# A change to a kernel

A Trainium2 kernel in raw Bass. Each change is traced through the code before it is run; then its result is given, and at the end why.

## The inputs

From the reference program:

~~~python
kernel_name = 'mk_recurrent_d4_jaxref_r8_51d1ce'
~~~

The reference program's inputs, by name, type and shape:

~~~text
L0_attn_x: float32 [16, 256, 128]
L0_attn_mask: bool [256, 256]
L0_attn_Wq: float32 [128, 128]
L0_attn_Wk: float32 [128, 128]
L0_attn_Wv: float32 [128, 128]
L0_attn_Wout: float32 [128, 128]
L0_ffn_Win: float32 [128, 64]
L0_ffn_bin_: float32 [64]
L0_ffn_W1: float32 [64, 16]
L0_ffn_b1: float32 [64, 16]
L0_ffn_W2: float32 [64, 16]
L0_ffn_b2: float32 [64]
L0_ffn_Wout: float32 [64, 128]
L0_ffn_bout: float32 [128]
L1_attn_W_q: float32 [128, 128]
L1_attn_b_q: float32 [128]
L1_attn_W_k: float32 [128, 128]
L1_attn_b_k: float32 [128]
L1_attn_W_v: float32 [128, 128]
L1_attn_b_v: float32 [128]
L1_attn_W_o: float32 [128, 128]
L1_attn_b_o: float32 [128]
L1_ffn_Ws: float32 [8, 128]
L1_ffn_bs: float32 [8]
L1_ffn_W1: float32 [8, 128, 128]
L1_ffn_b1: float32 [8, 128]
L1_ffn_W2: float32 [8, 128, 128]
L1_ffn_b2: float32 [8, 128]
L2_attn_ln_g: float32 [128]
L2_attn_ln_b: float32 [128]
L2_attn_W_in: float32 [128, 512]
L2_attn_conv_w: float32 [256, 1, 4]
L2_attn_conv_b: float32 [256]
L2_attn_W_xp: float32 [256, 40]
L2_attn_W_dt: float32 [8, 256]
L2_attn_dt_bias: float32 [256]
L2_attn_A_log: float32 [256, 16]
L2_attn_D_skip: float32 [256]
L2_attn_W_out: float32 [256, 128]
L2_ffn_Wr: float32 [128, 16]
L2_ffn_br: float32 [16]
L2_ffn_W1: float32 [16, 128, 512]
L2_ffn_b1: float32 [16, 512]
L2_ffn_W2: float32 [16, 512, 128]
L2_ffn_b2: float32 [16, 128]
L3_attn_Wq: float32 [128, 128]
L3_attn_bq: float32 [128]
L3_attn_Wk: float32 [128, 128]
L3_attn_bk: float32 [128]
L3_attn_Wv: float32 [128, 128]
L3_attn_bv: float32 [128]
L3_attn_Wg: float32 [128, 1]
L3_attn_bg: float32 [1]
L3_ffn_wqkv: float32 [2, 128, 1536]
L3_ffn_q_scale: float32 [2, 64]
L3_ffn_k_scale: float32 [2, 64]
L3_ffn_wo: float32 [2, 512, 128]
L3_ffn_ln_g: float32 [2, 128]
L3_ffn_ln_b: float32 [2, 128]
L3_ffn_w1: float32 [2, 128, 682]
L3_ffn_b1: float32 [2, 682]
L3_ffn_w2: float32 [2, 341, 128]
L3_ffn_b2: float32 [2, 128]
~~~

## The kernel

This version passes the check below. Parts that the changes do not touch are left out, as marked.

~~~python
# ... lines 1 to 7 stand in the diff
ALU = mybir.AluOpType
ACT = mybir.ActivationFunctionType
AX = mybir.AxisListType
D = 128
SEQ = 256
NB = 2
T = NB * SEQ
TT = T // 128
NH, DH = 16, 8
NG = 4
E1 = 8
E2, HID2 = 16, 512
DI, NS, DTR, TAPS = 256, 16, 8, 4
DEPTH, LH, LD, WIN = 2, 8, 64, 64
# ... lines 22 to 29 stand in the diff
        out[name] = (at, width)
        at += width
    return out, at
# ... lines 33 to 38 left out
W1 = [("q", 128), ("kv", 256), ("o", 128), ("bq", 1), ("bkv", 256), ("bo", 1), ("s", E1), ("bs", E1),
      ("w1", E1 * 128), ("b1", E1), ("w2", E1 * 128), ("b2", 128)]
W2 = [("g", 1), ("b", 1), ("win", 2 * 2 * 128), ("conv", 2 * TAPS), ("cb", 2), ("xp", 2 * (DTR + 2 * NS)), ("dt", DI),
# ... lines 42 to 53 stand in the diff
    def __call__(self, ins):
        self.n += 1
        ins.then_inc(self.sem, 1)
# ... lines 57 to 69 stand in the diff
            nc.gpsimd.sem_clear(range(start, a + 1))
            start = b
    nc.all_engine_barrier(sem_only=True)
LN_SEMS = "ln_mean ln_centred ln_square ln_var ln_rstd xn_ready "
GATE_SEMS = "gate_log gate_arg gate_sigmoid "
LINKS = "act_link dve_link pool_link "
def ln_tensor(nc, pe, s, c, src, PB, n=0):
# ... lines 77 to 79 left out
def ln_scalar(nc, act, s, c, PB, link, n=0):
    act.wait_ge(s.ln_centred, n + 1)
    nc.scalar.activation(c.lnsq[:], c.lnc[:], ACT.Square).then_inc(s.ln_square, 1)
# ... lines 83 to 94 stand in the diff
    nc.scalar.activation(c.ga[:], c.ga[:], ACT.Ln, bias=c.one).then_inc(s.gate_log, 1)
    act.wait_ge(s.gate_arg, 1)
    nc.scalar.activation(c.gb[:], c.gb[:], ACT.Exp).then_inc(s.gate_sigmoid, 1)
def gate_vector(nc, dve, s, c, link):
    dve.wait_ge(s.gate_log, 1)
    nc.vector.scalar_tensor_tensor(out=c.gb[:], in0=c.Y[:], scalar=0.0, in1=c.ga[:],
                                   op0=ALU.min, op1=ALU.subtract).then_inc(s.gate_arg, 1)
    link(nc.vector.tensor_tensor(c.lnc[:], c.S[:], c.Y[:], ALU.mult))
# ... lines 103 to 119 stand in the diff
    for g in range(NG):
        nc.tensor.matmul(PB[:, 4 + g, :], w.k[:, g * 128:(g + 1) * 128], c.XN[:], start=True, stop=True).then_inc(s.k_ready, 1)
    pe.wait_ge(s.q_copied, 1)
    for t in range(TT):
        last = nc.tensor.matmul(PB[:, 0, t * 128:(t + 1) * 128], c.XN[:, t * 128:(t + 1) * 128], w.v,
                                start=True, stop=True)
    last.then_inc(s.v_ready, 1)
# ... lines 127 to 219 stand in the diff
    vp = PB[:, 0, :].rearrange("p (a c) -> p a c", c=DH)
    if masked:
# ... lines 222 to 224 left out
        last.then_inc(s.v_copied, 1)
    else:
# ... lines 227 to 323 stand in the diff
           "routeT_copied keep_ready hid_ready hid_done ffn_ready y_ready count_ready count_taken yT_ready saved ")
# ... lines 325 to 331 stand in the diff
            @block.tensor
            def _(pe):
# ... lines 334 to 395 left out
                for t in range(TT):
                    last = nc.tensor.transpose(PB[:, 0, t * 128:(t + 1) * 128], c.Y[:, t * 128:(t + 1) * 128], c.ident)
                last.then_inc(s.yT_ready, 1)
# ... lines 399 to 404 stand in the diff
                act.wait_ge(s.q_ready, 1)
                nc.scalar.activation(b.QF[:], PB[:, 1, :], ACT.Relu, bias=w.bq).then_inc(s.qf_relu, 1)
# ... lines 407 to 411 left out
                for e in range(E1):
                    act.wait_ge(s.hid_ready, e + 1)
                    if e >= 2:
                        act.wait_ge(s.ffn_ready, e - 1)
                    nc.scalar.activation(b.H[:, e % 2, :], PB[:, 4 + e % 2, :], ACT.Relu, bias=w.b1[:, e:e + 1]).then_inc(s.hid_done, 1)
# ... lines 417 to 423 stand in the diff
                link(nc.vector.tensor_reduce(b.M1[:], b.LO[:], AX.X, ALU.max))
                nc.vector.tensor_tensor(b.LO[:], b.LO[:], b.M1[:].unsqueeze(2).broadcast_to([128, TT, E1]),
                                        ALU.subtract).then_inc(s.logits_shifted, 1)
# ... lines 427 to 456 left out
                nc.vector.tensor_tensor(r.base[:], r.base[:], PB[:, 1, TT * E1:TT * E1 + E1], ALU.add).then_inc(s.count_taken, 1)
                link(nc.vector.tensor_tensor(b.WK[:], b.WK[:], b.OH[:], ALU.mult))
                nc.vector.tensor_reduce(r.rank[:, bass.ts(it, TT)], b.WK[:], AX.X, ALU.add)
# ... lines 460 to 466 stand in the diff
                nc.vector.tensor_scalar(c.S[:], PB[:, 1, :], w.bo, None, ALU.add).then_inc(s.att_done, 1)
# ... lines 468 to 513 left out
def layer2(nc, c, w, wf, PB):
    with ExitStack() as ctx:
# ... lines 516 to 526 left out
        with nc.Block() as block:
# ... lines 528 to 594 left out
                last.then_inc(s.mamba_ready, 1)
# ... lines 596 to 601 stand in the diff
                nc.scalar.activation(b.EX[:], b.LO[:], ACT.Exp).then_inc(s.route_exp, 1)
                for k in range(2):
                    act.wait_ge(s.xz_ready, 3 + k)
                    nc.scalar.activation(b.ZS[:, k, :], PB[:, 2 + k, :], ACT.Silu).then_inc(s.silu_z, 1)
# ... lines 606 to 619 stand in the diff
                    act.wait_ge(s.ffn_ready, HTILES * (e + 1))
# ... lines 621 to 646 left out
                gate_scalar(nc, act, s, c, link)
# ... lines 648 to 656 stand in the diff
                rank = c.rank16.unsqueeze(1).broadcast_to([128, TT, E2])
# ... lines 658 to 748 left out
            def _(pool):
# ... lines 750 to 762 left out
                for n in range(NS):
# ... lines 764 to 772 left out
                    if n:
# ... lines 774 to 777 left out
                            last.then_inc(s.y_summed, 1)
# ... lines 779 to 792 stand in the diff
            def _(pe):
                ln_tensor(nc, pe, s, c, c.X[:], PB)
                pe.wait_ge(s.xn_ready, 1)
                nc.tensor.matmul(PB[:, 2, :], w.grow, c.XN[:], start=True, stop=True)
# ... lines 797 to 819 stand in the diff
                act.wait_ge(s.gi_ready, 1)
# ... lines 821 to 833 stand in the diff
                dve.wait_ge(s.gate_raw, 1)
                dve.wait_ge(s.gate_exp, 1)
# ... lines 836 to 840 left out
                for t in range(TT):
# ... lines 842 to 849 left out
                    last = nc.vector.tensor_scalar(b.PQ[:, t, :], b.T1[:], 1e-32, None, ALU.max)
# ... lines 851 to 865 stand in the diff
            "out_ready layer_done ")
NW = SEQ // WIN
NT = LI // 128
FT = [(0, 128), (128, 128), (256, HIDL - 256)]
def layer3_ffn(nc, c, ws, PB):
# ... lines 871 to 877 stand in the diff
        with nc.Block() as block:
            @block.tensor
            def _(pe):
                for l in range(DEPTH):
# ... lines 882 to 884 left out
                    for u in range(U + 1):
# ... lines 886 to 889 left out
                        if u < NB * 3:
                            sq, o = divmod(u, 3)
# ... lines 892 to 909 left out
                    for m in range(A + 3):
                        if m < A:
                            hp, sq = divmod(m, NB)
                            if m >= 2:
                                pe.wait_ge(s.win_shifted, a0 + m - 1)
                            for win in range(NW):
                                q0 = sq * SEQ + win * WIN
                                k0 = q0 - WIN if win else q0
# ... lines 918 to 934 left out
                        if 0 <= v < A:
                            hp, sq = divmod(v, NB)
# ... lines 937 to 961 left out
                    for i, (f0, fn) in enumerate(FT):
                        pe.wait_ge(s.hid_ready, 3 * l + i + 1)
                        last = nc.tensor.matmul(PB[:, 0, :], w.w2[0:fn, i * 128:(i + 1) * 128], b.HH[0:fn, i, :], start=i == 0, stop=i == 2)
                    last.then_inc(s.out_ready, 1)
# ... lines 966 to 971 stand in the diff
                        if u < U:
# ... lines 973 to 978 left out
                        if u < NB * 3:
                            sq, o = divmod(u, 3)
# ... lines 981 to 989 left out
                    for m in range(A + 4):
# ... lines 991 to 1002 left out
                        if 0 <= v and v % NB == NB - 1:
                            hp = v // NB
# ... lines 1005 to 1008 left out
                            nc.scalar.activation(b.RG[:, hp % 2, :], b.LG[:], ACT.Exp, scale=-1.0).then_inc(s.ctx_recip, 1)
                            act.wait_ge(s.ctx_recip, l * NT + hp + 1)
                    ln_scalar(nc, act, s, c, PB, link, l)
# ... lines 1012 to 1017 stand in the diff
            def _(dve):
# ... lines 1019 to 1025 left out
                for l in range(DEPTH):
# ... lines 1027 to 1054 left out
                    for m in range(A + 5):
                        if m < A:
# ... lines 1057 to 1061 left out
                            nc.vector.tensor_tensor(b.SH[:, m % 2, :].rearrange("p (w k) -> p w k", k=128), pw,
                                                    b.MX[:].unsqueeze(2).broadcast_to([128, NW, 128]), ALU.subtract).then_inc(s.win_shifted, 1)
                            dve.wait_ge(s.win_shifted, a0 + m + 1)
                        v = m - 5
# ... lines 1066 to 1077 stand in the diff
                        dve.wait_ge(s.val_ready, 3 * l + i + 1)
                        nc.vector.scalar_tensor_tensor(out=b.HH[0:fn, i, :], in0=PB[0:fn, 5 + i, :], scalar=w.ba[0:fn, i:i + 1],
                                                       in1=b.G[0:fn, i, :], op0=ALU.add, op1=ALU.mult).then_inc(s.hid_ready, 1)
# ... lines 1081 to 1100 left out
def network(nc, x, consts, w0, w1, w2, w2f, w3, w3f, out, layers):
    tokens = x.shape[0]
    chunks = tokens // T
    with ExitStack() as ctx:
        def sb(name, parts):
            return ctx.enter_context(nc.sbuf_tensor(name, [128, columns(parts)[1]], F32))
        pieces = [("consts", CONSTS, consts), ("w0s", W0, w0), ("w1s", W1, w1), ("w2s", W2, w2), ("w3s", W3, w3), ("w3fs", W3F, w3f)]
# ... lines 1108 to 1121 stand in the diff
            with nc.Block() as block:
# ... lines 1123 to 1135 left out
                def _(dve):
# ... lines 1137 to 1139 left out
                    w1 = v0.w1.rearrange("p (m h) -> p m h", h=16)
                    nc.vector.tensor_tensor(w1, w1, win, ALU.mult)
                    w2 = v0.w2.rearrange("p (i d) -> p i d", d=128)
# ... lines 1143 to 1156 left out
        x_mid = nc.dram_tensor("x_mid", (chunks * 128, T), F32, kind="Internal").ap()
# ... lines 1158 to 1164 stand in the diff
            with nc.Block() as block:
# ... lines 1166 to 1189 left out
        with nc.Fori(0, chunks) as it:
            with ExitStack() as io:
                s = semaphores(nc, io, GATE_SEMS + "x_loaded s_loaded y_loaded yT_ready y_ready act_link dve_link ")
                with nc.Block() as block:
# ... lines 1194 to 1199 left out
                    def _(pe):
                        pe.wait_ge(s.y_loaded, 16)
                        for t in range(TT):
                            last = nc.tensor.transpose(PB[:, 0, t * 128:(t + 1) * 128], c.XI0[:, t, :], c.ident)
# ... lines 1204 to 1209 stand in the diff
                    def _(dve):
                        dve.wait_ge(s.yT_ready, 1)
                        nc.vector.tensor_copy(c.Y[:], PB[:, 0, :]).then_inc(s.y_ready, 1)
# ... lines 1213 to 1240 left out
def constants():
# ... lines 1242 to 1268 left out
    base = (half + f(0.4 * LD)) / f(1.4 * LD)
    scale = base[None, :] ** ((t - SEQ // 2) / f(WIN // 2))[:, None]
# ... lines 1271 to 1290 left out
def pack(parts, arrays):
    at, width = columns(parts)
# ... lines 1293 to 1300 left out
def layouts(i):
# ... lines 1302 to 1304 left out
    w0 = dict(q=heads_apart(i["L0_attn_Wq"]), k=heads_apart(i["L0_attn_Wk"]), v=i["L0_attn_Wv"], out=out0,
              w1=rep(i["L0_ffn_W1"].reshape(-1)), win=i["L0_ffn_Win"],
# ... lines 1307 to 1310 left out
    w1 = dict(q=i["L1_attn_W_q"].T, kv=np.concatenate([i["L1_attn_W_k"].T, i["L1_attn_W_v"].T], 1), o=i["L1_attn_W_o"].T,
              bq=i["L1_attn_b_q"][:, None], bkv=rep(np.concatenate([i["L1_attn_b_k"], i["L1_attn_b_v"]])),
              bo=i["L1_attn_b_o"][:, None], s=i["L1_ffn_Ws"].T, bs=rep(i["L1_ffn_bs"]), w1=side(i["L1_ffn_W1"]),
              b1=i["L1_ffn_b1"].T, w2=side(i["L1_ffn_W2"]), b2=i["L1_ffn_b2"])
    halves = lambda a: side(a.reshape(2, 128, -1))
    w2 = dict(g=i["L2_attn_ln_g"][:, None], b=i["L2_attn_ln_b"][:, None], win=i["L2_attn_W_in"],
              conv=halves(i["L2_attn_conv_w"]), cb=cols(i["L2_attn_conv_b"]), xp=halves(i["L2_attn_W_xp"]), dt=i["L2_attn_W_dt"],
              dtb=cols(i["L2_attn_dt_bias"]), alog=halves(i["L2_attn_A_log"]), dskip=cols(i["L2_attn_D_skip"]),
              out=halves(i["L2_attn_W_out"]), r=i["L2_ffn_Wr"], br=rep(i["L2_ffn_br"]), b1=cols(i["L2_ffn_b1"]), b2=i["L2_ffn_b2"].T)
# ... lines 1320 to 1350 left out
~~~

## The check

Each version is built for the chip and then run in the instruction-level simulator with its race detector on. The run must end, and the outputs must be finite and agree with the reference within bounds. A version can fail by a data race, a semaphore race, a deadlock, NaN or inf, wrong values, a read of memory that it has not written, or a refusal by the build. The simulator fills memory that was never written with NaN and refuses most reads of bytes that still belong to an earlier tile.

## Change 1, to the kernel above

~~~diff
--- before.py
+++ after.py
@@ -1,7 +1,7 @@
 import concourse.bass as bass
 from concourse import mybir
 from contextlib import ExitStack
-from types import SimpleNamespace
+from collections import namedtuple
 import numpy as np
 F32 = mybir.dt.float32
 BF16 = mybir.dt.bfloat16
@@ -22,8 +22,12 @@
 LI = LH * LD
 HIDL = int(D * 4 * 2 / 3)
 BIG = 3.0e38
+EXP_LN = "natural_log_exp_and_others"
+LN = "natural_log"
 PEN_SCALE = 1.0e16
 NORM_SCALE = float(2 ** 16)
+def record(**fields):
+    return namedtuple("Record", list(fields))(**fields)
 def columns(parts):
     at, out = 0, {}
     for name, width in parts:
@@ -42,12 +46,12 @@
       ("dtb", 2), ("alog", 2 * NS), ("dskip", 2), ("out", 2 * 128), ("r", E2), ("br", E2), ("b1", E2 * 4), ("b2", E2)]
 W2F = [("w1", E2 * HID2), ("w2", E2 * 4 * 128)]
 W3 = [("q", 512), ("k", 512), ("v", 128), ("bq", 4), ("bk", 4), ("bv", 128), ("gcol", 1), ("grow", 128), ("bg", 1)]
-W3F = [("qkv", 3 * LI), ("qs", 1), ("ks", 1), ("o", 4 * 128), ("lg", 1), ("lb", 1), ("wa", HIDL), ("wg", HIDL),
+W3F_LAYER = [("qkv", 3 * LI), ("qs", 1), ("ks", 1), ("o", 4 * 128), ("lg", 1), ("lb", 1), ("wa", HIDL), ("wg", HIDL),
        ("ba", 3), ("bgl", 3), ("w2", 3 * 128), ("b2", 1)]
-W3F = [(f"{n}{l}", w) for l in range(DEPTH) for n, w in W3F]
+W3F = [(f"{n}{l}", w) for l in range(DEPTH) for n, w in W3F_LAYER]
 def view(tensor, parts):
     at, _ = columns(parts)
-    return SimpleNamespace(**{n: tensor[:, a:a + w] for n, (a, w) in at.items()})
+    return record(**{n: tensor[:, a:a + w] for n, (a, w) in at.items()})
 class Link:
     def __init__(self, eng, sem):
         self.eng, self.sem, self.n = eng, sem, 0
@@ -57,13 +61,13 @@
         self.eng.wait_ge(self.sem, self.n)
         return ins
 def semaphores(nc, ctx, names):
-    return SimpleNamespace(**{n: ctx.enter_context(nc.semaphore(n)) for n in names.split()})
+    return record(**{n: ctx.enter_context(nc.semaphore(n)) for n in names.split()})
 def buffers(nc, ctx, tag, **shapes):
-    return SimpleNamespace(**{n: ctx.enter_context(nc.sbuf_tensor(f"{tag}_{n}", [128, *s[:-1]] if s[-1] is BF16 else [128, *s],
+    return record(**{n: ctx.enter_context(nc.sbuf_tensor(f"{tag}_{n}", [128, *s[:-1]] if s[-1] is BF16 else [128, *s],
                                                                   BF16 if s[-1] is BF16 else F32))
                               for n, s in shapes.items()})
 def clear(nc, s):
-    nums = sorted(x.num for x in s.__dict__.values())
+    nums = sorted({x.num for x in s})
     start = nums[0]
     for a, b in zip(nums, nums[1:] + [None]):
         if b != a + 1:
@@ -83,12 +87,19 @@
     act.wait_ge(s.ln_var, n + 1)
     link(nc.scalar.activation(c.lnr[:], PB[:, 1, :], ACT.Ln, bias=c.eps))
     nc.scalar.activation(c.lnr[:], c.lnr[:], ACT.Exp, scale=-0.5).then_inc(s.ln_rstd, 1)
-def ln_vector(nc, dve, s, c, src, dst, PB, n=0):
+def ln_vector(nc, dve, s, c, src, dst, PB, link, n=0):
     dve.wait_ge(s.ln_mean, n + 1)
     nc.vector.tensor_tensor(c.lnc[:], src, PB[:, 0, :], ALU.subtract).then_inc(s.ln_centred, 1)
     dve.wait_ge(s.ln_centred, n + 1)
     dve.wait_ge(s.ln_rstd, n + 1)
-    return nc.vector.tensor_tensor(dst, c.lnc[:], c.lnr[:], ALU.mult)
+    link(nc.vector.tensor_tensor(c.lnt[:], c.lnr[:], c.lnr[:], ALU.mult))
+    link(nc.vector.scalar_tensor_tensor(out=c.lnt[:], in0=PB[:, 1, :], scalar=c.eps, in1=c.lnt[:], op0=ALU.add, op1=ALU.mult))
+    link(nc.vector.scalar_tensor_tensor(out=c.lnt[:], in0=c.lnt[:], scalar=-3.0, in1=c.lnr[:], op0=ALU.add, op1=ALU.mult))
+    return nc.vector.scalar_tensor_tensor(out=dst, in0=c.lnc[:], scalar=-0.5, in1=c.lnt[:], op0=ALU.mult, op1=ALU.mult)
+def divide(nc, dst, num, den, recip, tmp, link):
+    link(nc.vector.tensor_tensor(tmp, den, recip, ALU.mult))
+    link(nc.vector.scalar_tensor_tensor(out=tmp, in0=tmp, scalar=-2.0, in1=recip, op0=ALU.add, op1=ALU.mult))
+    return nc.vector.scalar_tensor_tensor(out=dst, in0=num, scalar=-1.0, in1=tmp, op0=ALU.mult, op1=ALU.mult)
 def gate_scalar(nc, act, s, c, link):
     link(nc.scalar.activation(c.ga[:], c.Y[:], ACT.Abs))
     link(nc.scalar.activation(c.ga[:], c.ga[:], ACT.Exp, scale=-1.0))
@@ -103,17 +114,25 @@
     dve.wait_ge(s.gate_sigmoid, 1)
     link(nc.vector.tensor_tensor(c.lnc[:], c.lnc[:], c.gb[:], ALU.mult))
     link(nc.vector.tensor_tensor(c.X[:], c.X[:], c.lnc[:], ALU.add))
-ATT_SEMS = ("q_ready k_ready v_ready q_copied k_copied v_copied scores_ready max_taken maxT_ready shifted "
-            "scoresT_ready exp_done probs_ready ctx_ready ctx_copied den_ready den_taken recip_ready "
+ATT_SEMS = ("scores_read q_ready k_ready v_ready q_copied k_copied v_copied scores_ready scores_masked max_taken exp_done "
+            "probT_ready probT_copied ctx_ready ctx_copied den_ready den_logged den_taken recip_ready "
             "ctx_scaled att_ready att_done zeroed ")
-UNITS = 16
-LAG_T, LAG_C, LAG_V, LAG_O, LAG_D = 5, 6, 7, 10, 11
+UNITS = NH * NB
+GU = UNITS // NG
+LAG_T, LAG_P, LAG_V, LAG_O, LAG_D = 4, 5, 7, GU + 6, GU + 9
+STEPS = UNITS - GU + LAG_D + 1
+SBANKS, TBANKS = 4, 2
+BUFS = 4
+TBUFS = 3
 def unit(m):
-    return m // 4, m % 4 // 2, m % 2
+    return m // GU, m % GU // 4, m % 4
+def group_at(i, lag):
+    g, r = divmod(i - lag, GU)
+    return g if r == 0 and 0 <= g < NG else None
 def att_buffers(nc, ctx, tag, **more):
-    return buffers(nc, ctx, tag, QP=[NG, T], KP=[NG, T], VT=[TT, NH, 32], MP=[TT, NG, 4, 32], PT=[2, 2, 2, SEQ],
-                   OS=[NG, T], LG=[T], RG=[2, T], Z=[NG, T], **more)
-def att_tensor(nc, pe, s, c, w, b, PB, w_out):
+    return buffers(nc, ctx, tag, QP=[NG, T], KP=[NG, T], VT=[TT, NH, 32], MX=[BUFS, 2], PP=[BUFS, 2, SEQ], PT=[BUFS, 2, SEQ],
+                   OS=[2, T], LG=[T], RG=[2, T], DT=[T], Z=[NG, T], **more)
+def att_tensor(nc, pe, s, c, w, b, PB, w_out, fill=None):
     pe.wait_ge(s.xn_ready, 1)
     for g in range(NG):
         nc.tensor.matmul(PB[:, g, :], w.q[:, g * 128:(g + 1) * 128], c.XN[:], start=True, stop=True).then_inc(s.q_ready, 1)
@@ -127,93 +146,102 @@
     pe.wait_ge(s.q_copied, NG)
     pe.wait_ge(s.k_copied, NG)
     pe.wait_ge(s.v_copied, 1)
-    for n in range(UNITS + LAG_D - 3):
-        if n < UNITS:
-            g, sq, jp = unit(n)
-            if n:
-                pe.wait_ge(s.max_taken, n)
-            for j in (2 * jp, 2 * jp + 1):
+    for i in range(STEPS):
+        if i < UNITS and i % 2 == 0:
+            if i + 2 > SBANKS:
+                pe.wait_ge(s.scores_read, i + 2 - SBANKS)
+            for qt in range(2):
+                for u in (i, i + 1):
+                    g, sq, j = unit(u)
+                    q0 = sq * SEQ + qt * 128
+                    last = nc.tensor.matmul(PB[:, u % SBANKS, qt * SEQ:(qt + 1) * SEQ], b.QP[32 * j:32 * j + 32, g, q0:q0 + 128],
+                                            b.KP[32 * j:32 * j + 32, g, sq * SEQ:(sq + 1) * SEQ], start=True, stop=True)
+            last.then_inc(s.scores_ready, 2)
+        m = i - LAG_T
+        if 0 <= m < UNITS:
+            pe.wait_ge(s.exp_done, m + 1)
+            if m >= TBANKS:
+                pe.wait_ge(s.probT_copied, m - TBANKS + 1)
+            for kt in range(2):
                 for qt in range(2):
-                    q0 = sq * SEQ + qt * 128
-                    last = nc.tensor.matmul(PB[:, j % 2, qt * SEQ:(qt + 1) * SEQ], b.QP[32 * j:32 * j + 32, g, q0:q0 + 128],
-                                            b.KP[32 * j:32 * j + 32, g, sq * SEQ:(sq + 1) * SEQ], start=True, stop=True)
-            last.then_inc(s.scores_ready, 1)
-        g, r = divmod(n - LAG_T, 4)
-        if r == 0 and 0 <= g < NG:
-            pe.wait_ge(s.max_taken, 4 * g + 4)
-            if g >= 2:
-                pe.wait_ge(s.den_taken, g - 1)
-            for t in range(TT):
-                last = nc.tensor.transpose(PB[:, 6, t * 128:(t + 1) * 128],
-                                           b.MP[:, t, g, :, :].rearrange("p j c -> p (j c)"), c.ident)
-            last.then_inc(s.maxT_ready, 1)
-        m = n - LAG_C
-        if 0 <= m < UNITS:
-            g, sq, jp = unit(m)
-            if m % 4 == 0:
-                pe.wait_ge(s.shifted, g + 1)
-            if m >= 2:
-                pe.wait_ge(s.exp_done, m - 1)
+                    last = nc.tensor.transpose(PB[:, SBANKS + m % TBANKS, kt * SEQ + qt * 128:kt * SEQ + qt * 128 + 128],
+                                               b.PP[:, m % BUFS, qt, kt * 128:(kt + 1) * 128], c.ident)
+            last.then_inc(s.probT_ready, 1)
+        m = i - LAG_V
+        if 0 <= m < UNITS and m % 2 == 0:
+            pe.wait_ge(s.probT_copied, m + 2)
+            if m % GU == 0 and m:
+                pe.wait_ge(s.ctx_copied, m // GU)
             for kt in range(2):
-                for j in (2 * jp, 2 * jp + 1):
-                    k0 = sq * SEQ + kt * 128
-                    last = nc.tensor.matmul(PB[:, 2 + 2 * (m % 2) + j % 2, kt * SEQ:(kt + 1) * SEQ],
-                                            b.KP[32 * j:32 * j + 32, g, k0:k0 + 128],
-                                            b.QP[32 * j:32 * j + 32, g, sq * SEQ:(sq + 1) * SEQ], start=True, stop=True)
-            last.then_inc(s.scoresT_ready, 1)
-        m = n - LAG_V
-        if 0 <= m < UNITS:
-            g, sq, jp = unit(m)
-            pe.wait_ge(s.probs_ready, m + 1)
-            if m % 4 == 0 and g:
-                pe.wait_ge(s.ctx_copied, g)
-            for kt in range(2):
-                for j in (2 * jp, 2 * jp + 1):
+                for u in (m, m + 1):
+                    g, sq, j = unit(u)
                     last = nc.tensor.matmul(PB[32 * j:32 * j + 32, 7, sq * SEQ:(sq + 1) * SEQ],
-                                            b.VT[:, 2 * sq + kt, 4 * g + j, :], b.PT[:, m % 2, j % 2, kt, :],
+                                            b.VT[:, 2 * sq + kt, 4 * g + j, :], b.PT[:, u % BUFS, kt, :],
                                             start=kt == 0, stop=kt == 1, tile_position=(0, 32 * j))
-            last.then_inc(s.ctx_ready, 1)
-        g, r = divmod(n - LAG_D, 4)
-        if r == 0 and 0 <= g < NG:
+            last.then_inc(s.ctx_ready, 2)
+        g = group_at(i, LAG_D)
+        if g is not None:
             pe.wait_ge(s.ctx_copied, g + 1)
-            pe.wait_ge(s.shifted, min(NG, g + 2))
-            nc.tensor.matmul(PB[:, 6, :], c.sumsel, b.OS[:, g, :], start=True, stop=True).then_inc(s.den_ready, 1)
+            if g:
+                pe.wait_ge(s.den_taken, g)
+            nc.tensor.matmul(PB[:, 6, :], c.sumsel, b.OS[:, g % 2, :], start=True, stop=True).then_inc(s.den_ready, 1)
+        if fill and i >= UNITS + LAG_T:
+            fill(i - UNITS - LAG_T)
+    if fill:
+        for k in range(STEPS - UNITS - LAG_T, 9):
+            fill(k)
     for g in range(NG):
         pe.wait_ge(s.ctx_scaled, g + 1)
         last = nc.tensor.matmul(PB[:, 0, :], w_out[:, g * 128:(g + 1) * 128], b.Z[:, g, :], start=g == 0, stop=g == NG - 1)
     last.then_inc(s.att_ready, 1)
-def att_scalar(nc, act, s, c, b, PB, link, bias, masked):
+def att_scalar(nc, act, s, c, b, PB, link, bias, masked, fill=None):
     for g in range(NG):
         act.wait_ge(s.q_ready, g + 1)
         nc.scalar.activation(b.QP[:, g, :], PB[:, g, :], ACT.Identity, scale=float(DH) ** -0.5,
                              bias=bias[:, g:g + 1] if masked else 0.0).then_inc(s.q_copied, 1)
-    for n in range(LAG_C, UNITS + LAG_D - 3):
-        m = n - LAG_C
-        if m < UNITS:
-            act.wait_ge(s.scoresT_ready, m + 1)
-            if m >= 2:
-                act.wait_ge(s.ctx_ready, m - 1)
-            k = 2 + 2 * (m % 2)
-            nc.scalar.activation(b.PT[:, m % 2].rearrange("p j k q -> p (j k q)"),
-                                 PB[:, k:k + 2, :].rearrange("p j q -> p (j q)"), ACT.Exp).then_inc(s.exp_done, 1)
-        g, r = divmod(n - LAG_O, 4)
-        if r == 0 and 0 <= g < NG:
-            act.wait_ge(s.ctx_ready, 4 * g + 4)
-            nc.scalar.activation(b.OS[:, g, :], PB[:, 7, :], ACT.Copy).then_inc(s.ctx_copied, 1)
-        g, r = divmod(n - LAG_D, 4)
-        if r == 0 and 0 <= g < NG:
+    for i in range(STEPS):
+        if i < UNITS:
+            act.wait_ge(s.max_taken, i + 1)
+            if i >= BUFS:
+                act.wait_ge(s.probT_ready, i - BUFS + 1)
+            for qt in range(2):
+                src = b.TS[:, i % TBUFS, qt, :] if masked else PB[:, i % SBANKS, qt * SEQ:(qt + 1) * SEQ]
+                last = nc.scalar.activation(b.PP[:, i % BUFS, qt, :], src, ACT.Exp, scale=-1.0, bias=b.MX[:, i % BUFS, qt:qt + 1])
+            last.then_inc(s.exp_done, 1)
+        m = i - LAG_P
+        if masked and 0 <= m < UNITS:
+            act.wait_ge(s.probT_ready, m + 1)
+            if m >= BUFS:
+                act.wait_ge(s.ctx_ready, m - BUFS + 1)
+            nc.scalar.activation(b.PT[:, m % BUFS].rearrange("p k q -> p (k q)"), PB[:, SBANKS + m % TBANKS, :],
+                                 ACT.Copy).then_inc(s.probT_copied, 1)
+        g = group_at(i, LAG_O)
+        if g is not None:
+            act.wait_ge(s.ctx_ready, GU * (g + 1))
+            if g >= 2:
+                act.wait_ge(s.ctx_scaled, g - 1)
+            nc.scalar.activation(b.OS[:, g % 2, :], PB[:, 7, :], ACT.Copy).then_inc(s.ctx_copied, 1)
+        g = group_at(i, LAG_D)
+        if g is not None:
             act.wait_ge(s.den_ready, g + 1)
-            nc.scalar.activation(b.LG[:], PB[:, 6, :], ACT.Ln).then_inc(s.den_taken, 1)
-            act.wait_ge(s.den_taken, g + 1)
+            nc.scalar.activation(b.LG[:], PB[:, 6, :], ACT.Ln).then_inc(s.den_logged, 1)
+            act.wait_ge(s.den_logged, g + 1)
             if g >= 2:
                 act.wait_ge(s.ctx_scaled, g - 1)
             nc.scalar.activation(b.RG[:, g % 2, :], b.LG[:], ACT.Exp, scale=-1.0).then_inc(s.recip_ready, 1)
             act.wait_ge(s.recip_ready, g + 1)
+        if fill and i >= UNITS + LAG_T:
+            fill(i - UNITS - LAG_T)
+    if fill:
+        for k in range(STEPS - UNITS - LAG_T, 9):
+            fill(k)
 def att_vector(nc, dve, s, c, w, b, PB, link, masked):
     for g in range(NG):
         dve.wait_ge(s.k_ready, g + 1)
-        kb = w.bk[:, g:g + 1] if masked else c.kone
-        nc.vector.tensor_scalar(b.KP[:, g, :], PB[:, 4 + g, :], kb, None, ALU.add).then_inc(s.k_copied, 1)
+        if masked:
+            nc.vector.tensor_scalar(b.KP[:, g, :], PB[:, 4 + g, :], w.bk[:, g:g + 1], -1.0, ALU.add, ALU.mult).then_inc(s.k_copied, 1)
+        else:
+            nc.vector.tensor_scalar(b.KP[:, g, :], PB[:, 4 + g, :], -1.0, None, ALU.mult).then_inc(s.k_copied, 1)
     dve.wait_ge(s.zeroed, 1)
     dve.wait_ge(s.v_ready, 1)
     vt = b.VT[:].rearrange("p t h c -> p (t h) c")[:, :, 0:DH]
@@ -227,97 +255,93 @@
         nc.vector.tensor_copy(vt, vp).then_inc(s.v_copied, 1)
     if masked:
         dve.wait_ge(s.logpen_ready, 1)
-    for n in range(UNITS + 2):
-        if n < UNITS:
-            g, sq, jp = unit(n)
-            dve.wait_ge(s.scores_ready, n + 1)
-            out = b.MP[:, 2 * sq:2 * sq + 2, g, 2 * jp:2 * jp + 2, DH].rearrange("p t j -> p j t")
-            src = PB[:, 0:2, :].rearrange("p j (t k) -> p j t k", k=SEQ)
+    for i in range(STEPS + 1):
+        if i < UNITS:
+            g, sq, j = unit(i)
+            dve.wait_ge(s.scores_ready, i + 1)
+            src = PB[:, i % SBANKS, :].rearrange("p (t k) -> p t k", k=SEQ)
             if masked:
-                for j in range(2):
-                    last = nc.vector.tensor_tensor(b.TS[:, j, :], PB[:, j, :],
-                                                   b.LP[:, 2 * sq:2 * sq + 2, :].rearrange("p t k -> p (t k)"), ALU.add)
-                link(last)
-                src = b.TS[:].rearrange("p j (t k) -> p j t k", k=SEQ)
-            nc.vector.tensor_reduce(out, src, AX.X, ALU.max).then_inc(s.max_taken, 1)
-            dve.wait_ge(s.max_taken, n + 1)
-        g, r = divmod(n - LAG_T, 4)
-        if r == 0 and 0 <= g < NG:
-            dve.wait_ge(s.maxT_ready, g + 1)
-            nc.vector.tensor_tensor(b.QP[:, g, :], b.QP[:, g, :], PB[:, 6, :], ALU.subtract).then_inc(s.shifted, 1)
-def att_gpsimd(nc, pool, s, c, b, link, masked):
+                if i >= TBUFS:
+                    dve.wait_ge(s.exp_done, i - TBUFS + 1)
+                nc.vector.tensor_tensor(b.TS[:, i % TBUFS], src, b.LP[:, 2 * sq:2 * sq + 2, :], ALU.subtract).then_inc(s.scores_masked, 1)
+                dve.wait_ge(s.scores_masked, i + 1)
+                src = b.TS[:, i % TBUFS]
+            nc.vector.tensor_reduce(b.MX[:, i % BUFS, :], src, AX.X, ALU.min).then_inc(s.max_taken, 1)
+        m = i - LAG_P
+        if not masked and 0 <= m < UNITS:
+            dve.wait_ge(s.probT_ready, m + 1)
+            if m >= BUFS:
+                dve.wait_ge(s.ctx_ready, m - BUFS + 1)
+            nc.vector.tensor_copy(b.PT[:, m % BUFS].rearrange("p k q -> p (k q)"),
+                                  PB[:, SBANKS + m % TBANKS, :]).then_inc(s.probT_copied, 1)
+        g = group_at(i, LAG_D + 1)
+        if g is not None:
+            dve.wait_ge(s.recip_ready, g + 1)
+            r, dt = b.RG[:, g % 2, :], b.DT[:]
+            nc.vector.tensor_tensor(dt, PB[:, 6, :], r, ALU.mult).then_inc(s.den_taken, 1)
+            dve.wait_ge(s.den_taken, g + 1)
+            link(nc.vector.scalar_tensor_tensor(out=dt, in0=dt, scalar=-2.0, in1=r, op0=ALU.add, op1=ALU.mult))
+            nc.vector.scalar_tensor_tensor(out=b.Z[:, g, :], in0=b.OS[:, g % 2, :], scalar=-1.0, in1=dt,
+                                           op0=ALU.mult, op1=ALU.mult).then_inc(s.ctx_scaled, 1)
+            dve.wait_ge(s.ctx_scaled, g + 1)
+def att_gpsimd(nc, pool, s, b, link):
     link(nc.gpsimd.memset(b.VT[:], 0.0))
-    link(nc.gpsimd.memset(b.MP[:], 0.0))
     nc.gpsimd.memset(b.VT[:, :, :, DH:DH + 1].rearrange("p t h c -> p (t h) c"), 1.0).then_inc(s.zeroed, 1)
-    for n in range(LAG_C, UNITS + LAG_D - 3):
-        m = n - LAG_C
-        if masked and m < UNITS:
-            g, sq, jp = unit(m)
-            pool.wait_ge(s.exp_done, m + 1)
-            pt = b.PT[:, m % 2].rearrange("p j k q -> p j (k q)")
-            pen = b.PEN[:, 2 * sq:2 * sq + 2, :].rearrange("p k q -> p (k q)")
-            if m == 0:
-                pool.wait_ge(s.penT_copied, 1)
-            for j in range(2):
-                last = nc.gpsimd.tensor_tensor(pt[:, j, :], pt[:, j, :], pen, ALU.mult)
-            last.then_inc(s.probs_masked, 1)
-        g, r = divmod(n - LAG_D, 4)
-        if r == 0 and 0 <= g < NG:
-            pool.wait_ge(s.recip_ready, g + 1)
-            nc.gpsimd.tensor_tensor(b.Z[:, g, :], b.OS[:, g, :], b.RG[:, g % 2, :], ALU.mult).then_inc(s.ctx_scaled, 1)
-L0_SEMS = LN_SEMS + ATT_SEMS.replace("probs_ready ", "") + GATE_SEMS + LINKS + "hid_ready hid_done ffn_ready y_ready "
+L0_SEMS = LN_SEMS + ATT_SEMS + GATE_SEMS + LINKS + "hid_ready hid_done ffn_ready y_ready "
 def layer0(nc, c, w, PB):
     with ExitStack() as ctx:
         s = semaphores(nc, ctx, L0_SEMS)
-        clear_set = SimpleNamespace(**s.__dict__)
-        s.probs_ready = s.exp_done
+        s = s._replace(scores_read=s.exp_done)
         b = att_buffers(nc, ctx, "l0", H=[2, T])
         with nc.Block() as block:
             @block.tensor
             def _(pe):
                 ln_tensor(nc, pe, s, c, c.X[:], PB)
-                att_tensor(nc, pe, s, c, w, b, PB, w.out)
-                for i in range(9):
+                def hidden_layer(i):
+                    if i > 8:
+                        return
                     if i < 8:
                         if i >= 2:
                             pe.wait_ge(s.hid_done, i - 1)
-                        nc.tensor.matmul(PB[:, 1 + i % 2, :], w.w1[:, i * 128:(i + 1) * 128], c.XN[:],
+                        else:
+                            pe.wait_ge(s.exp_done, UNITS)
+                        nc.tensor.matmul(PB[:, 2 + i % 2, :], w.w1[:, i * 128:(i + 1) * 128], c.XN[:],
                                          start=True, stop=True).then_inc(s.hid_ready, 1)
                     if i:
                         pe.wait_ge(s.hid_done, i)
-                        last = nc.tensor.matmul(PB[:, 3, :], w.w2[:, (i - 1) * 128:i * 128], b.H[:, (i - 1) % 2, :],
-                                                start=i == 1, stop=i == 8)
-                        if i < 8:
-                            last.then_inc(s.ffn_ready, 1)
-                last.then_inc(s.ffn_ready, 1)
+                        nc.tensor.matmul(PB[:, 1, :], w.w2[:, (i - 1) * 128:i * 128], b.H[:, (i - 1) % 2, :],
+                                         start=i == 1, stop=i == 8).then_inc(s.ffn_ready, 1)
+                att_tensor(nc, pe, s, c, w, b, PB, w.out, hidden_layer)
             @block.scalar
             def _(act):
                 link = Link(act, s.act_link)
+                act.preload_act_table_set(EXP_LN)
                 ln_scalar(nc, act, s, c, PB, link)
-                att_scalar(nc, act, s, c, b, PB, link, None, False)
-                for i in range(8):
-                    act.wait_ge(s.hid_ready, i + 1)
-                    if i >= 2:
-                        act.wait_ge(s.ffn_ready, i - 1)
-                    nc.scalar.activation(b.H[:, i % 2, :], PB[:, 1 + i % 2, :], ACT.Relu, bias=w.b1c[:, i:i + 1]).then_inc(s.hid_done, 1)
+                def hidden_layer(i):
+                    if i < 8:
+                        act.wait_ge(s.hid_ready, i + 1)
+                        if i >= 2:
+                            act.wait_ge(s.ffn_ready, i - 1)
+                        nc.scalar.activation(b.H[:, i % 2, :], PB[:, 2 + i % 2, :], ACT.Relu, bias=w.b1c[:, i:i + 1]).then_inc(s.hid_done, 1)
+                att_scalar(nc, act, s, c, b, PB, link, None, False, hidden_layer)
                 act.wait_ge(s.y_ready, 1)
                 gate_scalar(nc, act, s, c, link)
             @block.vector
             def _(dve):
                 link = Link(dve, s.dve_link)
-                ln_vector(nc, dve, s, c, c.X[:], c.XN[:], PB).then_inc(s.xn_ready, 1)
+                ln_vector(nc, dve, s, c, c.X[:], c.XN[:], PB, link).then_inc(s.xn_ready, 1)
                 att_vector(nc, dve, s, c, w, b, PB, link, False)
                 dve.wait_ge(s.att_ready, 1)
                 dve.wait_ge(s.xn_ready, 1)
                 link(nc.vector.tensor_tensor(c.S[:], PB[:, 0, :], c.XN[:], ALU.add))
                 dve.wait_ge(s.ffn_ready, 8)
-                nc.vector.tensor_scalar(c.Y[:], PB[:, 3, :], w.bout, None, ALU.add).then_inc(s.y_ready, 1)
+                nc.vector.tensor_scalar(c.Y[:], PB[:, 1, :], w.bout, None, ALU.add).then_inc(s.y_ready, 1)
                 dve.wait_ge(s.y_ready, 1)
                 gate_vector(nc, dve, s, c, link)
             @block.gpsimd
             def _(pool):
-                att_gpsimd(nc, pool, s, c, b, Link(pool, s.pool_link), False)
-        clear(nc, clear_set)
+                att_gpsimd(nc, pool, s, b, Link(pool, s.pool_link))
+        clear(nc, s)
 L1_SEMS = (LN_SEMS + LINKS + "q_ready qf_relu qf_ready kv_ready kv_biased kf_ready kvsum_ready "
            "kvsum_masked num_ready den_ready recip_ready ctx_scaled att_ready att_done ones_set "
            "logits_ready logits_shifted route_exp pmax_ready route_ready pmaxT_ready routeT_ready xp_ready "
@@ -325,7 +349,7 @@
 def layer1(nc, c, w, r, it, x_mid, s_mid, PB):
     with ExitStack() as ctx:
         s = semaphores(nc, ctx, L1_SEMS)
-        b = buffers(nc, ctx, "l1", QF=[T], KV=[TT, 257], KM=[NB, 128], KS=[NB, 128], RG=[T], LG=[T], CT=[T],
+        b = buffers(nc, ctx, "l1", QF=[T], KV=[TT, 257], KM=[NB, 128], KS=[NB, 128], RG=[T], LG=[T], CT=[T], DN=[T],
                     LO=[TT, E1], EX=[TT, E1], OH=[TT, E1], WK=[TT, E1], M1=[TT], SM=[TT], PX=[TT, 128],
                     XP=[T], OT=[T], PEN=[T, BF16], H=[2, T])
         with nc.Block() as block:
@@ -399,6 +423,7 @@
             @block.scalar
             def _(act):
                 link = Link(act, s.act_link)
+                act.preload_act_table_set(EXP_LN)
                 ln_scalar(nc, act, s, c, PB, link)
                 act.wait_ge(s.logits_shifted, 1)
                 nc.scalar.activation(b.EX[:], b.LO[:], ACT.Exp).then_inc(s.route_exp, 1)
@@ -417,7 +442,7 @@
             @block.vector
             def _(dve):
                 link = Link(dve, s.dve_link)
-                ln_vector(nc, dve, s, c, c.X[:], c.XN[:], PB).then_inc(s.xn_ready, 1)
+                ln_vector(nc, dve, s, c, c.X[:], c.XN[:], PB, link).then_inc(s.xn_ready, 1)
                 dve.wait_ge(s.logits_ready, 1)
                 link(nc.vector.tensor_tensor(b.LO[:], PB[:, 0, 0:TT * E1].rearrange("p (t e) -> p t e", e=E1),
                                              w.bs.unsqueeze(1).broadcast_to([128, TT, E1]), ALU.add))
@@ -460,7 +485,8 @@
                 nc.vector.tensor_copy(r.route[:, bass.ts(it, TT), :], b.OH[:])
                 dve.wait_ge(s.recip_ready, 1)
                 dve.wait_ge(s.num_ready, 1)
-                nc.vector.tensor_tensor(b.CT[:], PB[:, 6, :], b.RG[:], ALU.mult).then_inc(s.ctx_scaled, 1)
+                link(nc.vector.tensor_scalar(b.DN[:], PB[:, 7, :], c.aeps, None, ALU.add))
+                divide(nc, b.CT[:], PB[:, 6, :], b.DN[:], b.RG[:], b.LG[:], link).then_inc(s.ctx_scaled, 1)
                 dve.wait_ge(s.att_ready, 1)
                 dve.wait_ge(s.ffn_ready, E1 + 1)
                 nc.vector.tensor_copy(c.Y[:], PB[:, 3, :]).then_inc(s.y_ready, 1)
@@ -596,6 +622,7 @@
             @block.scalar
             def _(act):
                 link = Link(act, s.act_link)
+                act.preload_act_table_set(EXP_LN)
                 ln_scalar(nc, act, s, c, PB, link)
                 ln_scalar(nc, act, s, c, PB, link, 1)
                 act.wait_ge(s.logits_shifted, 1)
@@ -606,14 +633,17 @@
                 for k in range(2):
                     act.wait_ge(s.conv_done, k + 1)
                     nc.scalar.activation(b.XC[:, k, :], b.XC[:, k, :], ACT.Silu).then_inc(s.silu_x, 1)
+                act.preload_act_table_set(EXP_LN)
                 act.wait_ge(s.xd_ready, 1)
                 nc.scalar.activation(b.DTL[0:DTR, :], PB[0:DTR, 5, :], ACT.Copy).then_inc(s.dtl_copied, 1)
                 nc.scalar.activation(b.BC[0:32, :], PB[0:32, 6, :], ACT.Copy).then_inc(s.bc_copied, 1)
                 act.wait_ge(s.dt_raw, 1)
                 link(nc.scalar.activation(b.EE[:], b.DL[:], ACT.Abs))
                 nc.scalar.activation(b.EE[:], b.EE[:], ACT.Exp, scale=-1.0).then_inc(s.dt_exp, 1)
+                act.preload_act_table_set(LN)
                 act.wait_ge(s.dt_u, 1)
                 nc.scalar.activation(b.DU[:], b.UU[:], ACT.Ln).then_inc(s.dt_log, 1)
+                act.preload_act_table_set(EXP_LN)
                 act.wait_ge(s.delta_ready, 1)
                 act.wait_ge(s.pads_set, 1)
                 def bank_out(e):
@@ -648,9 +678,9 @@
             @block.vector
             def _(dve):
                 link = Link(dve, s.dve_link)
-                ln_vector(nc, dve, s, c, c.X[:], c.XN[:], PB).then_inc(s.xn_ready, 1)
+                ln_vector(nc, dve, s, c, c.X[:], c.XN[:], PB, link).then_inc(s.xn_ready, 1)
                 dve.wait_ge(s.xn_ready, 1)
-                link(ln_vector(nc, dve, s, c, c.XN[:], b.XM[:], PB, 1))
+                link(ln_vector(nc, dve, s, c, c.XN[:], b.XM[:], PB, link, 1))
                 nc.vector.tensor_scalar(b.XM[:], b.XM[:], w.g, w.b, ALU.mult, ALU.add).then_inc(s.xm_ready, 1)
                 dve.wait_ge(s.logits_ready, 1)
                 spread = lambda x, k: x.unsqueeze(2).broadcast_to([128, TT, k])
@@ -779,14 +809,13 @@
                         add_bank(n - 1)
                 add_bank(E2 - 1)
         clear(nc, s)
-L3_SEMS = (LN_SEMS + ATT_SEMS + LINKS + "probs_masked logpen_ready penT_copied gate_ready gate_raw gate_exp gate_u "
-           "gi_ready penq_ready penT_ready ")
+L3_SEMS = (LN_SEMS + ATT_SEMS + LINKS + "logpen_ready gate_ready gate_raw gate_exp gate_u "
+           "gi_ready penq_ready ")
 def layer3_attention(nc, c, w, PB):
     with ExitStack() as ctx:
         s = semaphores(nc, ctx, L3_SEMS)
-        clear_set = SimpleNamespace(**s.__dict__)
-        s.probs_ready = s.probs_masked
-        b = att_buffers(nc, ctx, "l3", TS=[2, T], LP=[TT, SEQ], PEN=[TT, SEQ], PQ=[TT, SEQ], T1=[SEQ], T2=[SEQ], GA=[T + TT],
+        s = s._replace(scores_read=s.scores_masked)
+        b = att_buffers(nc, ctx, "l3", TS=[TBUFS, 2, SEQ], LP=[TT, SEQ], PQ=[TT, SEQ], T1=[SEQ], T2=[SEQ], GA=[T + TT],
                         GU=[T + TT], GJ=[T], NJ=[T], GI=[TT], AI=[TT], PI=[TT])
         with nc.Block() as block:
             @block.tensor
@@ -797,23 +826,18 @@
                 for t in range(TT):
                     last = nc.tensor.matmul(PB[:, 3, t:t + 1], c.XN[:, t * 128:(t + 1) * 128], w.gcol, start=True, stop=True)
                 last.then_inc(s.gate_ready, 1)
-                pe.wait_ge(s.penq_ready, 1)
-                for sq in range(NB):
-                    for kt in range(2):
-                        for qt in range(2):
-                            last = nc.tensor.transpose(PB[:, sq, kt * SEQ + qt * 128:kt * SEQ + qt * 128 + 128],
-                                                       b.PQ[:, 2 * sq + qt, kt * 128:(kt + 1) * 128], c.ident)
-                last.then_inc(s.penT_ready, 1)
-                pe.wait_ge(s.penT_copied, 1)
                 att_tensor(nc, pe, s, c, w, b, PB, c.unpad)
             @block.scalar
             def _(act):
                 link = Link(act, s.act_link)
+                act.preload_act_table_set(EXP_LN)
                 ln_scalar(nc, act, s, c, PB, link)
                 act.wait_ge(s.gate_raw, 1)
                 link(nc.scalar.activation(b.GU[:], b.GA[:], ACT.Abs))
                 link(nc.scalar.activation(b.GU[:], b.GU[:], ACT.Exp, scale=-1.0))
+                act.preload_act_table_set(LN)
                 nc.scalar.activation(b.GU[:], b.GU[:], ACT.Ln, bias=c.one).then_inc(s.gate_exp, 1)
+                act.preload_act_table_set(EXP_LN)
                 act.wait_ge(s.gate_u, 1)
                 link(nc.scalar.activation(b.GJ[:], b.GU[:, 0:T], ACT.Exp))
                 nc.scalar.activation(b.GI[:], b.GU[:, T:T + TT], ACT.Exp).then_inc(s.gi_ready, 1)
@@ -821,13 +845,15 @@
                 link(nc.scalar.activation(b.PI[:], b.GI[:], ACT.Exp, scale=-float(np.log(SEQ - 2)), bias=c.pow))
                 act.sem_inc(s.gi_ready, 1)
                 act.wait_ge(s.penq_ready, 1)
+                act.preload_act_table_set(LN)
                 link(nc.scalar.activation(b.LP[:], b.PQ[:], ACT.Ln, scale=PEN_SCALE))
+                act.preload_act_table_set(EXP_LN)
                 nc.scalar.activation(b.LP[:], b.LP[:], ACT.Identity, bias=c.lnpen).then_inc(s.logpen_ready, 1)
                 att_scalar(nc, act, s, c, b, PB, link, c.bqs, True)
             @block.vector
             def _(dve):
                 link = Link(dve, s.dve_link)
-                ln_vector(nc, dve, s, c, c.X[:], c.XN[:], PB).then_inc(s.xn_ready, 1)
+                ln_vector(nc, dve, s, c, c.X[:], c.XN[:], PB, link).then_inc(s.xn_ready, 1)
                 dve.wait_ge(s.gate_ready, 1)
                 nc.vector.tensor_scalar(b.GA[:, 0:T], PB[:, 2, :], w.bg, None, ALU.add)
                 nc.vector.tensor_scalar(b.GA[:, T:T + TT], PB[:, 3, 0:TT], w.bg, None, ALU.add).then_inc(s.gate_raw, 1)
@@ -851,15 +877,13 @@
                     if t < TT - 1:
                         link(last)
                 last.then_inc(s.penq_ready, 1)
-                dve.wait_ge(s.penT_ready, 1)
-                nc.vector.tensor_copy(b.PEN[:].rearrange("p t q -> p (t q)"), PB[:, 0:2, :].rearrange("p a q -> p (a q)")).then_inc(s.penT_copied, 1)
                 att_vector(nc, dve, s, c, w, b, PB, link, True)
                 dve.wait_ge(s.att_ready, 1)
                 link(nc.vector.tensor_copy(c.S[:], PB[:, 0, :]))
             @block.gpsimd
             def _(pool):
-                att_gpsimd(nc, pool, s, c, b, Link(pool, s.pool_link), True)
-        clear(nc, clear_set)
+                att_gpsimd(nc, pool, s, b, Link(pool, s.pool_link))
+        clear(nc, s)
 L3F_SEMS = (LN_SEMS + GATE_SEMS + LINKS + "pad_set shift_done raw_ready raw_copied squared norm_ready norm_taken norm_guarded rot_ready "
             "cos_done sin_done rnorm_ready rot_summed qk_ready v_ready v_copied win_ready win_shifted prob_ready probT_ready "
             "probT_copied ctx_ready ctx_recip ctx_scaled o_ready x_added hn_ready gate_in_ready gelu_done val_ready hid_ready "
@@ -871,7 +895,7 @@
     with ExitStack() as ctx:
         s = semaphores(nc, ctx, L3F_SEMS)
         b = buffers(nc, ctx, "l3f", HS=[NB, SEQ], HN=[T], RW=[2, T], SQ=[2, T], C1=[2, T], C2=[2, T], NR=[2, T], RN=[2, T],
-                    QK=[2 * NT, T], VL=[NB, 3, LI], MX=[NW], SH=[2, T], PP=[2, T], PT=[2, T], OF=[NT, T], LG=[T],
+                    QK=[2 * NT, T], VL=[NB, 3, LI], MX=[NW], SH=[2, T], PP=[2, T], PT=[2, T], OF=[NT, T], LG=[T], DT=[T],
                     RG=[2, T], G=[3, T], HH=[3, T])
         F = c.XN
         U, A = 2 * NT, NT * NB
@@ -966,6 +990,7 @@
             @block.scalar
             def _(act):
                 link = Link(act, s.act_link)
+                act.preload_act_table_set(EXP_LN)
                 for l in range(DEPTH):
                     w, u0, a0 = ws[l], l * U, l * A
                     for u in range(U + 1):
@@ -1012,6 +1037,7 @@
                     for i, (f0, fn) in enumerate(FT):
                         act.wait_ge(s.gate_in_ready, 3 * l + i + 1)
                         nc.scalar.activation(b.G[0:fn, i, :], PB[0:fn, 2 + i, :], ACT.Gelu, bias=w.bgl[0:fn, i:i + 1]).then_inc(s.gelu_done, 1)
+                    act.preload_act_table_set(EXP_LN)
                 act.wait_ge(s.layer_done, DEPTH)
                 gate_scalar(nc, act, s, c, link)
             @block.vector
@@ -1066,12 +1092,14 @@
                         if 0 <= v and v % NB == NB - 1:
                             hp = v // NB
                             dve.wait_ge(s.ctx_recip, l * NT + hp + 1)
-                            nc.vector.tensor_tensor(b.OF[:, hp, :], PB[:, 4 + 2 * (hp % 2), :], b.RG[:, hp % 2, :], ALU.mult).then_inc(s.ctx_scaled, 1)
+                            k = 4 + 2 * (hp % 2)
+                            divide(nc, b.OF[:, hp, :], PB[:, k, :], PB[:, k + 1, :], b.RG[:, hp % 2, :], b.DT[:], link).then_inc(s.ctx_scaled, 1)
+                            dve.wait_ge(s.ctx_scaled, l * NT + hp + 1)
                     dve.wait_ge(s.o_ready, l + 1)
                     link(nc.vector.tensor_tensor(F[:], F[:], PB[:, 2, :], ALU.add))
                     shift()
                     dve.wait_ge(s.shift_done, 2 * l + 2)
-                    link(ln_vector(nc, dve, s, c, b.HS[:].rearrange("p s t -> p (s t)"), b.HN[:], PB, l))
+                    link(ln_vector(nc, dve, s, c, b.HS[:].rearrange("p s t -> p (s t)"), b.HN[:], PB, link, l))
                     nc.vector.tensor_scalar(b.HN[:], b.HN[:], w.lg, w.lb, ALU.mult, ALU.add).then_inc(s.hn_ready, 1)
                     for i, (f0, fn) in enumerate(FT):
                         dve.wait_ge(s.gelu_done, 3 * l + i + 1)
@@ -1108,14 +1136,15 @@
         tiles = {n: sb(n, parts) for n, parts, _ in pieces}
         c = view(tiles["consts"], CONSTS)
         v0, v1, v2, v3 = view(tiles["w0s"], W0), view(tiles["w1s"], W1), view(tiles["w2s"], W2), view(tiles["w3s"], W3)
-        v3f = view(tiles["w3fs"], W3F)
-        ws = [SimpleNamespace(**{n[:-1]: t for n, t in v3f.__dict__.items() if n[-1] == str(l)}) for l in range(DEPTH)]
-        keep = buffers(nc, ctx, "keep", X=[T], XN=[T], S=[T], Y=[T], lnc=[T], lnsq=[T], lnr=[T], ga=[T], gb=[T],
-                       identb=[128, BF16], windowb=[512, BF16], aneg=[2 * NS], bqs=[4], rots=[2 * DEPTH, 128], XI0=[TT, 128])
-        c = SimpleNamespace(**c.__dict__, **keep.__dict__)
-        c.identb, c.windowb = keep.identb[:], keep.windowb[:]
-        c.rotq = [keep.rots[:, 2 * l, :] for l in range(DEPTH)]
-        c.rotk = [keep.rots[:, 2 * l + 1, :] for l in range(DEPTH)]
+        per_layer = columns(W3F)[1] // DEPTH
+        ws = [view(tiles["w3fs"][:, l * per_layer:(l + 1) * per_layer], W3F_LAYER) for l in range(DEPTH)]
+        keep = buffers(nc, ctx, "keep", X=[T], XN=[T], S=[T], Y=[T], lnc=[T], lnsq=[T], lnr=[T], lnt=[T], ga=[T], gb=[T],
+                       aneg=[2 * NS], bqs=[4], XI0=[TT, 128])
+        identb = ctx.enter_context(nc.sbuf_tensor("identb", [128, 128], BF16))
+        windowb = ctx.enter_context(nc.sbuf_tensor("windowb", [128, 512], BF16))
+        rots = ctx.enter_context(nc.sbuf_tensor("rots", [128, 2 * DEPTH, 128], F32))
+        c = record(**c._asdict(), **keep._asdict(), identb=identb[:], windowb=windowb[:],
+                   rotq=[rots[:, 2 * l, :] for l in range(DEPTH)], rotk=[rots[:, 2 * l + 1, :] for l in range(DEPTH)])
         PB = ctx.enter_context(nc.psum_tensor("PB", [128, 8, 512], F32))
         with ExitStack() as pro:
             s = semaphores(nc, pro, "loaded exped folded fold_ready dve_link")
@@ -1158,7 +1187,7 @@
         s_mid = nc.dram_tensor("s_mid", (chunks * 128, T), F32, kind="Internal").ap()
         y_mid = nc.dram_tensor("y_mid", (tokens, D), F32, kind="Internal").ap()
         with ExitStack() as first:
-            r = SimpleNamespace(base=first.enter_context(nc.sbuf_tensor("base", [128, E1], F32)),
+            r = record(base=first.enter_context(nc.sbuf_tensor("base", [128, E1], F32)),
                                 rank=first.enter_context(nc.sbuf_tensor("rank", [128, tokens // 128], F32)),
                                 route=first.enter_context(nc.sbuf_tensor("route", [128, tokens // 128, E1], F32)),
                                 y=first.enter_context(nc.sbuf_tensor("y", [128, tokens // 128, D], F32)))
@@ -1204,6 +1233,7 @@
                         last.then_inc(s.yT_ready, 1)
                     @block.scalar
                     def _(act):
+                        act.preload_act_table_set(EXP_LN)
                         act.wait_ge(s.y_ready, 1)
                         gate_scalar(nc, act, s, c, Link(act, s.act_link))
                     @block.vector
~~~

### Trace

1. The diff, in order.
 - `record` (a namedtuple) replaces SimpleNamespace; `clear` iterates over the record. The constants `EXP_LN` and `LN` are new.
 - `W3F_LAYER` is split from `W3F`.
 - `ln_vector` gets `link`, the buffer `lnt`, and a second read of PSUM bank 1. `divide` is new.
 - Attention is rewritten: units of one head and one sequence, score banks 0-3, transposed-probability banks 4-5, bank 6 for the denominator, bank 7 for the context, buffers MX, PP, PT, DT, and semaphores `scores_read`, `scores_masked`, `probT_*`, `den_logged`, `den_taken`.
 - Layer 0: the FFN runs as `fill` in banks 1, 2, 3.
 - Layer 1: `divide` with DN, LG and bank 7. Layer 2: `link` and table preloads.
 - Layer 3 attention: PEN, the penalty transposes and the `penT_ready`/`penT_copied` waits go; TS has three slots.
 - Layer 3 FFN: `divide` with DT. `network`: views, `rots`, `identb` and `windowb` are separate.

2. Records. `s._replace(scores_read=s.exp_done)` leaves one unused semaphore out of `clear`; nothing increments it. The set `{x.num for x in s}` removes the duplicate, and the range loop steps over the gap. `W3F` lays out all names of layer 0 and then all of layer 1, so slices of width `columns(W3F)[1] // DEPTH` = 3125 columns hit the same bytes as before. `record` with `c._asdict()` and `keep._asdict()` gets `identb`, `windowb`, `rotq` and `rotk` once each.

3. Space. Attention buffers: before 63488 bytes, after 8192*3 + 32 + 8192*2 + 4096 + 2048 + 4096 + 2048 + 8192 = 61472. `lnt` adds 2048. Layer 3 attention also drops PEN (4096) and adds 2048 to TS. With `lnt`, layer 1 and the layer 3 FFN grow by 4096 each. The total cannot be formed, since CONSTS, W0 and the layer 2 buffers are left out.

4. LayerNorm. r' = -0.5*r*((v+eps)*r*r - 3) is a Newton step for the reciprocal square root; the factors match. The new read of bank 1 by VectorE comes after `dve.wait_ge(s.ln_rstd, n + 1)`, so ScalarE has finished with that bank; only one input is in PSUM. `lnt` is chained through `link`. Signs in `divide`: tmp = (d*r-2)*r, times -num, gives num*r*(2-d*r). Correct.

5. Attention signs. KP = -k, so scores are -s. Masked: TS = -s-LP. MX takes the min, i.e. -max. `scale=-1.0, bias=b.MX` gives exp(s+LP-max). Correct, and a constant in LP cancels in the division by the denominator.

6. Are score banks reused too soon? UNITS=32, GU=8, STEPS=42. At i=4, PE waits `scores_read` >= 2, so units 0 and 1 have left banks 0 and 1. At i=30 it waits 28. Bank u%4 always receives row tile j = u%4, so two row tiles do not meet in a bank. In layer 0 the read is `exp_done`, which follows `max_taken`, covering both readers. In layer 3 only VectorE reads the scores, and `scores_masked` covers it.

7. Buffers. MX[i%4]: in layer 0 at i=5, the pair 4,5 waited `exp_done` >= 2, so unit 1 has been read. In layer 3, `exp_done` >= i-2. PP: `probT_ready` >= i-3 means unit i-4 is transposed. PT: `ctx_ready` >= m-3 means unit m-4 is used. TS: `exp_done` >= i-2 means unit i-3 is read. OS and RG at g=2 wait `ctx_scaled` >= 1. Each closes.

8. Can the pipeline deadlock? PE step i needs exp of step i-3 (scores) or i-4 (transposes), copies of step i-1 (`probT_copied` >= i-5), and `ctx_copied` from ACT step 8g+6 before context step 8g+7. ACT step i needs PE step i and DVE step i; DVE step i needs PE step i, and nothing in PE step i needs ACT or DVE of step i. Denominators: PE at 17, 25, 33, 41; DVE final at 18, 26, 34, 42, and range(STEPS+1) reaches 42. No cycle.

9. Layer 0 fill. PE calls fill(0..5) at steps 36..41, then 6..8; ACT does the same. Fill 0 waits `exp_done` >= 32 before bank 2, and bank 1 is written only from fill 1 on. `ffn_ready` reaches 8 through i=1..8, as `dve.wait_ge(s.ffn_ready, 8)` asks. H[i%2] waits `ffn_ready` >= i-1. Sound.

10. `then_inc(s.scores_ready, 2)` is raised only by PE. The Trainium skill's overview speaks of compute semaphores by 1 and does not say that 2 is refused. Waits at odd counts are met by the next even value, with both units done.

11. The removed block in layer 3. Waits that go: PE's `pe.wait_ge(s.penq_ready, 1)` and `pe.wait_ge(s.penT_copied, 1)`. What else did they hold back? Before them PE writes `nc.tensor.matmul(PB[:, 2, :], w.grow, c.XN[:], ...)` and `PB[:, 3, t:t + 1]` for t=0..3, then raises `gate_ready`. VectorE waits `gate_ready` and reads `PB[:, 2, :]` into `b.GA[:, 0:T]` and `PB[:, 3, 0:TT]` into GA's tail. Formerly `penq_ready`, raised much later on VectorE, ordered these reads before PE went on.

12. What PE does now after `gate_ready`: it enters `att_tensor`. Its first line is `pe.wait_ge(s.xn_ready, 1)`, already satisfied before the gate matmuls. Then `for g in range(NG): nc.tensor.matmul(PB[:, g, :], w.q...)`: g=0 bank 0, g=1 bank 1, g=2 bank 2, g=3 bank 3. No wait lies between. Does `q_ready` or `q_copied` help? The first `q_copied` wait comes after all q and k matmuls. Nothing VectorE raises after reading banks 2 and 3 (`gate_raw`) is waited on by PE.

13. Consequence: q matmul g=2 writes all 512 columns of bank 2 while VectorE reads it, or before it reads it. The same holds for bank 3 at g=3. The Trainium skill's PSUM page says that a TensorE write with a VectorE read on one bank and quadrant raises a collision and gives wrong data, and that nothing arbitrates. Banks 0 and 1 are safe: their LayerNorm readers finish before `xn_ready`.

14. Remaining places. Layer 1 newly reads bank 7 on VectorE, into DN for `divide`, and the layer 3 FFN `divide` newly reads bank k+1; the PE waits before their reuse are left out. Whether the table name "natural_log" is accepted is not shown.

15. Weighing. Layers 0 to 2 show no printed fault. In layer 3 attention the gate values in PSUM banks 2 and 3 are unordered against the q projection on every schedule, because the removed `penT_copied` wait was their only guard. The race detector should report this before wrong gate values reach an output. A build refusal remains a small possibility. Forecast: a data race on PSUM.

Verdict before the run: it fails with a data race (chance of passing: 4 in 100).

### Result

The version failed with a data race.

~~~text
PsumBankConflict: PSUM bank conflict (core 0): DVE READ(PB) and the earlier PE WRITE(PB) both use PSUM bank 2, partitions 0-31, and nothing orders them: the earlier instruction is PE instruction #3211 and engine DVE is only synchronized with PE instructions through #3208.
Prior Instruction I-2977 :  PE Matmult out=[dt.float32@PB_set+1024:[[4096, 128], [1, 512]]] in=[dt.float32@keep_XN_set:[[512, 128], [1, 512]], dt.float32@w3s_set+256:[[1418, 128], [1, 128]]] start_tensor_calc=True stop_tensor_calc=True tile_size=(128, 128) tile_position=(0, 0)  update:S[q_ready]++1
Current Instruction I-3662 : DVE TensorScalarPtr wait:S[gate_ready]>=1 out=[dt.float32@l3_GA_set:[[516, 128], [1, 512]]] in=[dt.float32@PB_set+1024:[[4096, 128], [1, 512]], dt.float32@w3s_set+1417:[[1418, 128], [1, 1]]] op0=AluOpType.add reverse0=False op1=AluOpType.bypass reverse1=False apply_transpose=False is_tensor_scalar_addr=False is_scalar_tensor_tensor=False is_tensor_tensor_scan=False negate_second_output=False 
~~~

## Trying a fix

Steps 12 and 13 of the trace found this. PE instruction #3211 is the g=2 q projection (`w3s_set+256`, q_ready) into bank 2; the DVE read waits only gate_ready, known through #3208. PE needs a wait on `gate_raw` before `att_tensor`.

~~~diff
--- before.py
+++ after.py
@@ -827,4 +827,5 @@
                     last = nc.tensor.matmul(PB[:, 3, t:t + 1], c.XN[:, t * 128:(t + 1) * 128], w.gcol, start=True, stop=True)
                 last.then_inc(s.gate_ready, 1)
+                pe.wait_ge(s.gate_raw, 1)
                 att_tensor(nc, pe, s, c, w, b, PB, c.unpad)
             @block.scalar
~~~

`gate_raw` rises on the bank 3 read, which follows the bank 2 read on VectorE, so the q matmuls come after both. VectorE raises it after waiting only for `gate_ready`, already raised by PE, so no cycle forms, and no buffer or count changes. The remaining risk is a second fault behind this one, likely in the layer 3 FFN, where `divide` reads bank k + 1 and the PE wait for its reuse is left out, or in the bounds. Chance of passing: 85 in 100.

The patched version passed the check.

The run confirms that waiting on `gate_raw` closes the race and that the fault feared in the layer 3 FFN, a guess at left-out lines, does not show; the patched version was not run on a chip. The patch cures the fault. It gives up overlap of the q matmuls for g=0 and g=1 with the gate reads; a wait before g=2 would keep that. "After waiting only for `gate_ready`" is false: the waits of `ln_vector` come earlier.

## Why change 1 failed

The Trainium skill's PSUM page gives the rule: a TensorE write and a VectorE read of one bank and quadrant must be ordered. Before the change, `penq_ready` and `penT_copied`, raised by VectorE after the gate reads, protected both banks. By that page an overlap on a chip (not run) raises `PSUM_COLLISION` with mostly wrong data. By the code, a late read takes q values as gate values.

The trace in hindsight. The forecast made before the first run was right. Steps 11 to 13 decided it.

Step 12, "Nothing VectorE raises after reading banks 2 and 3 (`gate_raw`) is waited on by PE", is false. `k_copied` and `v_copied` are such semaphores, but PE waits on them only after the q matmuls.

Step 15, "the removed `penT_copied` wait was their only guard", is false. The removed `penq_ready` wait guarded the reads as well, as step 11 had said.

Step 14 rested on left-out lines. The patched version keeps the new `divide` reads, the preload of "natural_log" and the increments by 2 of step 10, so the check accepts all three.

To carry over. When a block is removed from one engine's stream, list the waits that go with it. For each PSUM bank or buffer that the engine uses next, check that the remaining waits, directly or through a further engine, still order that use against the other engines' accesses that conflict with it. Here that was VectorE's last read of the bank.
